# A change to a kernel

A Trainium2 kernel in raw Bass. Each change is traced through the code before it is run; then its result is given, and at the end why.

## The inputs

From the reference program:

~~~python
kernel_name = 'mk_flamingo_gated_d1_seqx_r8_4a3878'
~~~

The reference program's inputs, by name, type and shape:

~~~text
x: float32 [16, 128, 128]
ctx_1024: float32 [16, 128, 128]
g_xattn: float32 [1]
g_ffn: float32 [1]
L0_xattn_Wq: float32 [128, 128]
L0_xattn_bq: float32 [128]
L0_xattn_Wk: float32 [128, 128]
L0_xattn_bk: float32 [128]
L0_xattn_Wv: float32 [128, 128]
L0_xattn_bv: float32 [128]
L0_xattn_Wo: float32 [128, 128]
L0_xattn_bo: float32 [128]
L0_ffn_gate_w: float32 [128, 8]
L0_ffn_gate_b: float32 [8]
L0_ffn_w1: float32 [8, 128, 512]
L0_ffn_b1: float32 [8, 512]
L0_ffn_w2: float32 [8, 512, 128]
L0_ffn_b2: float32 [8, 128]
~~~

## The kernel

This version passes the check below. Parts that the changes do not touch are left out, as marked.

~~~python
import numpy as np
import concourse.bass as bass
from concourse import mybir
from contextlib import ExitStack
SEQS, QLEN, D = 16, 128, 128
HEADS, HD = 16, 8
EXPERTS, HID = 8, 512
TOKENS = SEQS * QLEN
P = 128
CHUNK = 4
CT = CHUNK * QLEN
CHUNKS = SEQS // CHUNK
HALF = SEQS // 2
PAIRS = HEADS // 2
TERMS = 6
SLOTS = 8
HALVES = 2
# ... lines 18 to 23 stand in the diff
VZ = 2 * VW
HC = HID // P
CAP = TOKENS + P
TILES = TOKENS // P + EXPERTS - 1
RW = 2 * D + 1
WROW = HID + HC * D + HC
# ... lines 30 to 40 stand in the diff
    i32, u32 = mybir.dt.int32, mybir.dt.uint32
    ALU, ACT, AX = mybir.AluOpType, mybir.ActivationFunctionType, mybir.AxisListType
    ds = bass.ds
    rows_dram = nc.dram_tensor("rows_dram", [EXPERTS * CAP + P, RW], fp32, kind="Internal").ap()
    with ExitStack() as ctx:
        def sb(name, shape, dt=fp32):
            return ctx.enter_context(nc.sbuf_tensor(name, shape, dt))
        def sem(name):
            return ctx.enter_context(nc.semaphore(name))
        packs = {n: sb(f"{n}_pack", [P, sum(w for _, w in fields)], dt)
                 for n, fields, dt in (("first", FIRST_PACK, fp32), ("value", VALUE_PACK, fp32), ("late", LATE_PACK, fp32), ("half", HALF_PACK, bf16),
                                       ("row", ROW_PACK, fp32))}
        def field(pack, fields, name):
            at = 0
            for n, w in fields:
                if n == name:
                    return packs[pack][:, at:at + w]
# ... lines 58 to 74 stand in the diff
        veps = sb("veps", [P, SEQS])
        nmean = sb("nmean", [P, SEQS])
# ... lines 77 to 83 stand in the diff
        qst, kst = stack["q"], stack["k"]
        vall = sb("vall", [P, SEQS, PAIRS, 2 * VZ])
        smax = [sb(f"smax{u}", [P, 2, PAIRS]) for u in range(2)]
        nmax = [sb(f"nmax{u}", [P, 2, 2, PAIRS], bf16) for u in range(2)]
        nmaxT = [sb(f"nmaxT{u}", [2 * HEADS, P], bf16) for u in range(2)]
        probs = [sb(f"probs{u}", [P, HALVES, 2, CHUNK, P]) for u in range(2)]
        oT = [sb(f"oT{u}", [P, HALVES, P]) for u in range(2)]
        rsum = sb("rsum", [P, PAIRS, 2])
# ... lines 92 to 102 stand in the diff
        ntiles, ends, adjust = (sb(n, [P, EXPERTS]) for n in ("ntiles", "ends", "adjust"))
        tab8 = sb("tab8", [P, EXPERTS, EXPERTS])
        past = sb("past", [P, TILES, EXPERTS])
# ... lines 106 to 108 left out
        pad_rows = sb("pad_rows", [1, EXPERTS], i32)
# ... lines 110 to 123 left out
        b2r = sb("b2r", [P, D])
        b2p = sb("b2p", [P, D], bf16)
        b2m = sb("b2m", [P, D], bf16)
        pick = sb("pick", [P, TILES], bf16)
        first_pair, second_pair, shifted_pair = (ctx.enter_context(nc.psum_tensor(f"pair{i}", [P, 2 * CT], fp32))
                                                 for i in range(3))
        act_bank, dve_bank = (ctx.enter_context(nc.psum_tensor(f"bank{i}", [P, CT], fp32)) for i in (6, 7))
        score_pair = (first_pair, second_pair)
        bank = [pair[:, k * CT:(k + 1) * CT] for pair in (first_pair, second_pair, shifted_pair) for k in range(2)]
        bank += [act_bank[:, :], dve_bank[:, :]]
        pv_out = act_bank[:, 0:HALVES * P].rearrange("p (t q) -> p t q", t=HALVES)
# ... lines 135 to 141 stand in the diff
        s_xin = [sem(f"x_{c}_loaded") for c in range(CHUNKS)]
        s_cin = [sem(f"ctx_{c}_loaded") for c in range(CHUNKS)]
        s_gates = sem("gates_ready")
        s_slots = sem("other_slots_filled")
        s_ones = sem("ones_ready")
# ... lines 147 to 152 stand in the diff
        s_xb = sem("x_plus_bias_ready")
        s_pool = sem("pool_own_order")
        s_xn = {e: sem(f"xn_ready_by_{e}") for e in ("act", "dve")}
        s_xt = sem("xn_transposed")
        s_xtc = sem("xnT_ready")
        s_proj = {n: sem(f"{n}_projected") for n in "kq"}
        s_high = {n: sem(f"{n}_high_part_ready") for n in "kq"}
        s_rest = {n: sem(f"{n}_rest_ready") for n in "kq"}
# ... lines 161 to 163 left out
        s_v = sem("v_projected")
# ... lines 165 to 173 left out
        s_exp = sem("probs_halves_ready")
# ... lines 175 to 178 left out
        s_ht = sem("heads_transposed")
        s_htc = sem("headsT_ready")
# ... lines 181 to 190 stand in the diff
        s_rank = sem("ranks_ready")
        s_routed = sem("routed_rows_ready")
        s_scat = sem("routed_rows_scattered")
        s_tab = sem("tile_table_ready")
        s_padrow = sem("pad_rows_ready")
# ... lines 196 to 199 left out
        s_b2 = sem("b2_split")
# ... lines 201 to 211 left out
            def after(self, ins):
                self.n += 1
                ins.then_inc(self.sem, 1)
                self.eng.wait_ge(self.sem, self.base + self.n)
            def loop(self, i, length, since):
                self.base, self.n = since + i * length, 0
        def wait(eng, s, value):
            if not (isinstance(value, int) and value <= 0):
                eng.wait_ge(s, value)
# ... lines 221 to 228 left out
        def pipeline(eng, items, first, ring, one_step, more=None):
# ... lines 230 to 236 left out
            for n in range(items, items + first):
                straight(n)
                if more:
# ... lines 240 to 254 stand in the diff
            pipeline(eng, TILES, EXPERTS_FIRST, R, one_step)
        def experts_straight(one_step):
# ... lines 257 to 262 left out
        def seq_of(n):
            return n // CHUNK, tok(n % CHUNK)
        def pads(eng, parity):
# ... lines 266 to 271 stand in the diff
            def load_x(c):
                sp.dma_start(x[:, chunk(c), :], io["x"][:, chunk(c), :]).then_inc(s_xin[c], 16)
# ... lines 274 to 276 left out
            sp.dma_start(ctxT[:, CT:2 * CT], io["ctxT"][:, CT:2 * CT]).then_inc(s_cin[1], 16)
# ... lines 278 to 329 left out
        def _(pool):
            order = Order(pool, s_pool)
            G = nc.gpsimd
            order.after(G.memset(power[:, :], -0.5))
            for c in range(CHUNKS):
# ... lines 335 to 340 stand in the diff
                order.after(G.tensor_copy(part[n][u][:, 1, :], rest[n][c % RESTS][:, :]))
                G.tensor_tensor(part[n][u][:, 2, :], rest[n][c % RESTS][:, :], part[n][u][:, 1, :], ALU.subtract)\
                 .then_inc(s_low[n], 1)
            def add_bias(c):
                if c == 0:
# ... lines 346 to 354 stand in the diff
                pool.wait_ge(s_mx, HALVES * (n + 1))
                wait(pool, s_mt, n - 1)
                order.after(G.tensor_copy(nmax[n % 2][:, :, 0, :], smax[n % 2][:, :, :]))
# ... lines 358 to 365 left out
                elif n == 3:
                    lower_parts("k", 3)
                elif n == 4:
# ... lines 369 to 384 stand in the diff
                    ap=tokens[t % R][:, :].bitcast(u32), axis=0), result[t % R], None,
                    bounds_check=TOKENS - 1, oob_is_err=False).then_inc(s_out[t % R], 16)
# ... lines 387 to 389 left out
        def _(act):
            act.dma_start(packs["first"][:, :], io["first"]).then_inc(s_first, 16)
# ... lines 392 to 404 left out
            def normalise(c):
                act.wait_ge(s_shift1, c + 1)
                act.wait_ge(s_xin[c], 16)
                for b in range(c * CHUNK, c * CHUNK + ACT_BLOCKS):
                    ins = nc.scalar.activation(xn[:, b, :], x[:, b, :], ACT.Identity, bias=shift[:, b:b + 1],
                                               scale=rstd[:, b:b + 1])
# ... lines 411 to 418 stand in the diff
                act.wait_ge(s_v, c + 1)
                for r in range(2):
                    at = r * (VZ + VW)
                    ins = nc.scalar.activation(
# ... lines 423 to 440 left out
            act.wait_ge(s_row, 16)
            nc.scalar.activation(gates[:, :], gate_in, ACT.Tanh).then_inc(s_gates, 1)
# ... lines 443 to 449 stand in the diff
                        if t == 0:
                            wait(act, s_pv, s - 1)
                        act.wait_ge(s_s2, HALVES * s + t + 1)
                        nc.scalar.activation(probs[s % 2][:, t].rearrange("p h g q -> p (h g q)"), shifted_pair[:, :], ACT.Exp,
                                             scale=HD ** -0.5).then_inc(s_exp, 1)
                    if t == 0:
                        if v is not None:
                            act.wait_ge(s_pv, v + 1)
                        if m is not None:
                            act.wait_ge(s_mt, m + 1)
                        if v is not None:
                            nc.scalar.activation(oT[v % 2][:, :, :], pv_out, ACT.Copy).then_inc(s_ot, 1)
                        if m is not None:
                            wait(act, s_mrow[m % 2], 16 * (m // 2))
                            nc.scalar.activation(nmaxT[m % 2][:, :], max_turned, ACT.Copy).then_inc(s_mtc, 1)
                if h is not None:
# ... lines 466 to 485 stand in the diff
                if t := item(0):
                    act.wait_ge(s_tt, t.no + 1)
                    wait(act, s_up, t.no - R + 1)
                    nc.scalar.activation(rowsT[t.u], bank[0][:, 0:P], ACT.Copy).then_inc(s_ttc, 1)
# ... lines 490 to 498 left out
        def _(dve):
# ... lines 500 to 506 left out
            def ln_stats(c, src):
                for b in range(c * CHUNK, (c + 1) * CHUNK):
                    ins = V.bn_stats(stats[:, b, :], src[:, b, :])
                order.after(ins)
                for b in range(c * CHUNK, (c + 1) * CHUNK):
                    ins = V.bn_aggr(mv[:, b, :], stats[:, b, :])
                order.after(ins)
            def first_stats(c):
                dve.wait_ge(s_xin[c], 16)
                ln_stats(c, x)
                V.tensor_scalar(nmean[:, chunk(c)], mv[:, chunk(c), 0], -1.0, None, ALU.mult)
# ... lines 518 to 530 stand in the diff
                    ins = V.tensor_scalar(xn[:, b, :], x[:, b, :], mv[:, b, 0:1], rstd[:, b:b + 1], ALU.subtract, ALU.mult)
                ins.then_inc(s_xn["dve"], 1)
            def take_rest(n, c):
                dve.wait_ge(s_high[n], c + 1)
                wait(dve, s_low[n], c - RESTS + 1)
# ... lines 536 to 559 left out
            take_rest("q", 3)
            dve.wait_ge(s_w, 16)
# ... lines 562 to 568 stand in the diff
                        if t == 0:
                            wait(dve, s_nm, q - 1)
                        dve.wait_ge(s_s1, HALVES * q + t + 1)
                        V.reduce_max(smax[q % 2][:, :, CHUNK * t:CHUNK * (t + 1)],
                                     score_pair[t][:, :].rearrange("p (h g k) -> p h g k", h=2, g=CHUNK), axis=AX.X)\
                         .then_inc(s_mx, 1)
                if o is not None:
                    dve.wait_ge(s_wo, o + 1)
                if v is not None:
                    dve.wait_ge(s_ott, v + 1)
                    V.reciprocal(rsum[:, :, :], turned[:, :, :, HD]).then_inc(s_rs, 1)
                    dve.wait_ge(s_rs, v + 1)
                    wait(dve, s_ht, v)
                    V.tensor_tensor(heads_out[:, :, :, :], turned[:, :, :, 0:HD],
                                    rsum[:, :, :].unsqueeze(3).to_broadcast([P, PAIRS, 2, HD]), ALU.mult).then_inc(s_norm, 1)
# ... lines 584 to 669 stand in the diff
            E88 = [P, EXPERTS, EXPERTS]
            order.after(V.tensor_tensor(tab8[:, :, :], upto, ntiles[:, :].unsqueeze(1).to_broadcast(E88), ALU.mult))
            order.after(V.reduce_sum(ends[:, :], tab8[:, :, :], axis=AX.X))
# ... lines 673 to 708 left out
        def _(pe):
# ... lines 710 to 716 left out
            for c in range(CHUNKS):
# ... lines 718 to 726 left out
                ins.then_inc(s_v, 1)
                for by in s_xn.values():
                    pe.wait_ge(by, c + 1)
                wait(pe, s_xtc, c - 1)
                for t in range(CHUNK):
                    ins = nc.tensor.transpose(bank[c % 2][:, t * P:(t + 1) * P], xn[:, c * CHUNK + t, :], ident)
# ... lines 733 to 746 stand in the diff
                        c, u = seq_of(s)
                        if s == 0 and t == 0:
                            pe.wait_ge(s_rest["k"], CHUNKS)
                        if t == 0:
                            pe.wait_ge(s_mrow[s % 2], 16 * (s // 2 + 1))
                        wait(pe, s_exp, HALVES * s + t)
# ... lines 753 to 758 left out
                    if q is not None:
# ... lines 760 to 763 left out
                        wait(pe, s_mx, HALVES * (q - 1) + t + 1)
                        for g in range(CHUNK * t, CHUNK * (t + 1)):
                            for hp in range(2):
                                at = CT * hp + P * (g % CHUNK)
# ... lines 768 to 773 stand in the diff
                        wait(pe, s_ot, v)
                        for half in range(HALVES):
                            for r in range(2):
                                for j in range(CHUNK):
                                    ins = M(pv_out[32 * j:32 * j + VZ, half, :], vall[:, v, CHUNK * half + j, VZ * r:VZ * (r + 1)],
# ... lines 779 to 789 left out
                if h is not None:
                    pe.wait_ge(s_mtc, min(h + LAG_HT - LAG_MT + 1, SEQS))
                    wait(pe, s_htc, h)
                    pe.wait_ge(s_norm, h + 1)
                    nc.tensor.transpose(heads_turned, heads_out[:, :, :, :].rearrange("p j r d -> p (j r d)"), ident)\
                      .then_inc(s_ht, 1)
                if o is not None:
# ... lines 797 to 844 stand in the diff
            def expert_step(item):
                if t := item(0):
                    pe.wait_ge(s_tile[t.u], 16 * (t.lap + 1))
                    wait(pe, s_ttc, t.no)
                    nc.tensor.transpose(bank[0][:, 0:P], rows[t.u][:, D:2 * D], ident).then_inc(s_tt, 1)
# ... lines 850 to 870 left out
def kernel(x, ctx_1024, g_xattn, g_ffn, L0_xattn_Wq, L0_xattn_bq, L0_xattn_Wk, L0_xattn_bk, L0_xattn_Wv, L0_xattn_bv,
# ... lines 872 to 882 left out
    spare = np.zeros((P, RW), f)
    spare[:, 2 * D] = np.full(P, TOKENS, np.int32).view(f)
    b2f, mine = np.zeros((P, D), f), np.full((P, 1), -1, f)
    for k in range(NPART):
# ... lines 887 to 892 stand in the diff
        "before": np.triu(np.ones((P, P)), 1).astype(ml_dtypes.bfloat16),
        "eights": np.tile((EXPERTS - e).astype(f), (P, 1)), "region": np.tile((e * CAP).astype(f), (P, 1)),
        "upto": np.tile((e[None, :] <= e[:, None]).astype(f).reshape(1, -1), (P, 1)),
        "tiles_no": np.tile(np.arange(TILES, dtype=f), (P, 1)),
# ... lines 897 to 919 left out
~~~

## The check

Each version is built for the chip and then run in the instruction-level simulator with its race detector on. The run must end, and the outputs must be finite and agree with the reference within bounds. A version can fail by a data race, a semaphore race, a deadlock, NaN or inf, wrong values, a read of memory that it has not written, or a refusal by the build. The simulator fills memory that was never written with NaN and refuses most reads of bytes that still belong to an earlier tile.

## Change 1, to the kernel above

~~~diff
--- before.py
+++ after.py
@@ -18,6 +18,8 @@
 ROWS = 64
 MAX_SLOT, MAX_STEP = 6, 32
 PARTS, RESTS = 3, 2
+DX = D + EXPERTS
+GROUPS = ((0, 8), (8, 12), (12, 16))
 ACT_BLOCKS = 2
 NPART = 3
 VW = HD + 1
@@ -30,11 +32,11 @@
 WARM = 10
 EPS = 1e-5
 FIRST_PACK = (("wk", D), ("bk", 1), ("wq", D), ("bq", 1), ("ident", P), ("bv", 1))
-LATE_PACK = (("wo", D), ("gate_w", EXPERTS), ("eights", EXPERTS), ("region", EXPERTS), ("upto", EXPERTS * EXPERTS),
+LATE_PACK = (("wo", D), ("wo_gate", EXPERTS), ("gate_w", EXPERTS), ("wo_turned", D), ("bo_col", 1), ("one_col", 1), ("eights", EXPERTS), ("region", EXPERTS), ("upto", EXPERTS * EXPERTS),
              ("tiles_no", TILES), ("token_no", SEQS), ("b2f", D), ("my_expert", 1), ("spare", RW))
 VALUE_PACK = (("wv", D),)
-HALF_PACK = (("identb", P), ("before", P))
-ROW_PACK = (("bo", D), ("gate_b", EXPERTS), ("gates", 2))
+HALF_PACK = (("identb", P), ("before", P), ("regionb", EXPERTS))
+ROW_PACK = (("bo", D), ("bo_gate", EXPERTS), ("gate_b", EXPERTS), ("gates", 2))
 TERM_PARTS = {"q": (0, 1, 2, 0, 1, 0), "k": (0, 0, 0, 1, 1, 2)}
 def build(nc, io):
     fp32, bf16 = mybir.dt.float32, mybir.dt.bfloat16
@@ -58,17 +60,21 @@
                 at += w
         wk, bk, wq, bq, ident, bv = (field("first", FIRST_PACK, n) for n, _ in FIRST_PACK)
         wv = field("value", VALUE_PACK, "wv")
-        (wo, gate_w, eights, region, upto, tiles_no, token_no, b2f, my_expert, spare) = (
+        (wo, wo_gate, gate_w, wo_turned, bo_col, one_col, eights, region, upto, tiles_no, token_no, b2f, my_expert, spare) = (
             field("late", LATE_PACK, n) for n, _ in LATE_PACK)
         upto = upto.rearrange("p (e f) -> p e f", e=EXPERTS)
         token_no = token_no.bitcast(i32)
-        identb, before = (field("half", HALF_PACK, n) for n, _ in HALF_PACK)
-        bo, gate_b, gate_in = (field("row", ROW_PACK, n) for n, _ in ROW_PACK)
+        identb, before, regionb = (field("half", HALF_PACK, n) for n, _ in HALF_PACK)
+        bo, bo_gate, gate_b, gate_in = (field("row", ROW_PACK, n) for n, _ in ROW_PACK)
+        wo_wide, bo_wide = packs["late"][:, 0:DX], packs["row"][:, 0:DX]
         gates = sb("gates", [P, 2])
+        gate_sum = sb("gate_sum", [P, EXPERTS])
         onesb = sb("onesb", [P, P], bf16)
-        x = sb("x", [P, SEQS, D])
+        x_wide = sb("x", [P, SEQS, DX])
+        x, x_gate = x_wide[:, :, 0:D], x_wide[:, :, D:DX]
         routed = sb("routed", [P, SEQS, RW])
         x1, xn = routed[:, :, 0:D], routed[:, :, D:2 * D]
+        x1_wide, x1_gate = routed[:, :, 0:DX], routed[:, :, D:DX]
         ctxT = sb("ctxT", [P, TOKENS])
         stats = sb("stats", [P, SEQS, 6])
         mv = sb("mv", [P, SEQS, 2])
@@ -77,7 +83,7 @@
         shift = sb("shift", [P, SEQS])
         rstd = sb("rstd", [P, SEQS])
         power = sb("power", [P, SEQS])
-        xnT = sb("xnT", [P, CT])
+        std = sb("std", [P, SEQS])
         rest = {n: [sb(f"{n}_rest{u}", [P, CT]) for u in range(RESTS)] for n in "kq"}
         part = {n: [sb(f"{n}_part{u}", [P, NPART, CT], bf16) for u in range(PARTS)] for n in "kq"}
         stack = {n: sb(f"{n}_stack", [P, CHUNKS, PAIRS, CT], bf16) for n in "qk"}
@@ -92,11 +98,11 @@
         heads_out = sb("heads_out", [P, PAIRS, 2, HD])
         headsT = sb("headsT", [P, P])
         E3 = [P, SEQS, EXPERTS]
-        logit, escore, score, score2, hit = (sb(n, E3) for n in ("logit", "escore", "score", "score2", "hit"))
-        chosen = sb("chosen", E3)
+        logit, escore, score, hit = (sb(n, E3) for n in ("logit", "escore", "score", "hit"))
         chosenb = sb("chosenb", [P, SEQS + 1, EXPERTS], bf16)
-        r1, r2, r3, r4 = (sb(f"r{k}", [P, SEQS]) for k in range(1, 5))
-        weight = sb("weight", [P, SEQS])
+        mean_step, top, first_no, second_no, esum, second, usable, final_no, alone = (
+            sb(n, [P, SEQS]) for n in ("mean_step", "top", "first_no", "second_no", "esum", "second", "usable", "final_no", "alone"))
+        weight, offset = sb("weight", [P, SEQS]), sb("offset", [P, SEQS])
         count = sb("count", [P, EXPERTS])
         rowpos = sb("rowpos", [P, SEQS], u32)
         ntiles_i = sb("ntiles_i", [P, EXPERTS], i32)
@@ -135,7 +141,9 @@
         heads_turned = act_bank[:, 256:384]
         max_turned = act_bank[0:2 * HEADS, 384:384 + P // 2].bitcast(bf16)
         pv_turned = dve_bank[:, 0:HALVES * P]
-        projected = dve_bank[:, 256:384]
+        projected = dve_bank[:, 256:256 + DX]
+        x_gate_out = dve_bank[:, 392:392 + CHUNK * EXPERTS]
+        gate_consts = dve_bank[:, 424:424 + 3 * EXPERTS]
         s_w = sem("late_pack_loaded")
         s_half = sem("half_pack_loaded")
         s_wv = sem("value_weights_loaded")
@@ -147,6 +155,7 @@
         s_spare = sem("spare_stored")
         s_rstd = sem("rstd_ready")
         s_shift1 = sem("row_shift_ready")
+        s_std = sem("deviation_ready")
         s_veps = sem("variance_plus_eps_ready")
         s_first = sem("first_weights_loaded")
         s_row = sem("row_vectors_loaded")
@@ -181,10 +190,11 @@
         s_wo = sem("output_projected")
         s_x1 = sem("x1_ready")
         s_rs = sem("sums_inverted")
-        s_rxn = sem("route_xn_ready")
-        s_rxt = sem("route_xn_transposed")
-        s_rxtc = sem("route_xnT_ready")
-        s_gate = sem("gate_product_ready")
+        s_xgate = sem("x_gate_products_ready")
+        s_xgatec = sem("x_gate_products_taken")
+        s_logit = sem("gate_logits_ready")
+        s_weight = sem("row_weights_ready")
+        s_rows = sem("weighted_rows_ready")
         s_shift = sem("gate_logits_shifted")
         s_gexp = sem("gate_exp_ready")
         s_oh = sem("choice_ready")
@@ -240,15 +250,15 @@
                     more(n - items)
         LAG_MT, LAG_S2, LAG_PV, LAG_HT, LAG_OUT = 1, 3, 4, 5, 6
         LAG_UP, LAG_DOWN = 1, 2
-        ROUTE_BANKS = (4, 7)
+        RANK_BANKS = (None, 0, 2)
         EXPERTS_FIRST = 11
         assert (TILES - EXPERTS_FIRST) % R == 0 and EXPERTS_FIRST >= LAG_DOWN + R - 1
-        def attention(one_step, more):
+        def attention(one_step):
             for n in range(SEQS + LAG_OUT):
-                one_step(lambda lag: n - lag if 0 <= n - lag < SEQS else None)
-                if n >= SEQS:
-                    more(n - SEQS)
-        TURNS, SECOND_STATS, SECOND_ROWS = {2: 0, 3: 1, 5: 2}, {0: 0, 1: 1, 3: 2}, {1: 0, 2: 1, 4: 2}
+                one_step(n, lambda lag: n - lag if 0 <= n - lag < SEQS else None)
+        LAST = CHUNKS - 1
+        STATS_STEP = {10: 0, 14: 1, 18: 2}
+        RANK_STEP = 18
         def chunk(c):
             return slice(c * CHUNK, (c + 1) * CHUNK)
         def experts(eng, one_step):
@@ -266,6 +276,15 @@
             for e in range(parity, EXPERTS, 2):
                 first = eng.value_load(pad_rows[0:1, e:e + 1], min_val=0, max_val=EXPERTS * CAP)
                 eng.dma_start(rows_dram[ds(first, P), :], spare).then_inc(s_pad, 16)
+        def wide(a, at):
+            return a[:, at].unsqueeze(2).to_broadcast([P, at.stop - at.start, EXPERTS])
+        def every(a, at):
+            return a.unsqueeze(1).to_broadcast([P, at.stop - at.start, EXPERTS])
+        def group_ranks(g):
+            first, end = GROUPS[g]
+            width = end - first + (end == SEQS)
+            out = dve_bank[:, 392:] if g == 0 else bank[RANK_BANKS[g]]
+            return out[:, 0:width * EXPERTS].rearrange("p (t e) -> p t e", e=EXPERTS)
         block = ctx.enter_context(nc.Block())
         @block.sync
         def _(sp):
@@ -335,6 +354,7 @@
                 pool.wait_ge(s_veps, c + 1)
                 order.after(G.tensor_tensor(rstd[:, chunk(c)], veps[:, chunk(c)], power[:, chunk(c)], ALU.pow))
                 G.tensor_tensor(shift[:, chunk(c)], nmean[:, chunk(c)], rstd[:, chunk(c)], ALU.mult).then_inc(s_shift1, 1)
+                G.tensor_tensor(std[:, chunk(c)], veps[:, chunk(c)], rstd[:, chunk(c)], ALU.mult).then_inc(s_std, 1)
             def lower_parts(n, c):
                 u = c % PARTS
                 pool.wait_ge(s_rest[n], c + 1)
@@ -346,9 +366,41 @@
                     pool.wait_ge(s_gates, 1)
                     pool.wait_ge(s_xn["act"], CHUNKS)
                     pool.wait_ge(s_xn["dve"], CHUNKS)
-                    order.after(G.tensor_tensor(bo, bo, gates[:, 0:1].to_broadcast([P, D]), ALU.mult))
-                G.tensor_tensor(x[:, chunk(c), :], x[:, chunk(c), :], bo.unsqueeze(1).to_broadcast([P, CHUNK, D]), ALU.add)\
-                 .then_inc(s_xb, 1)
+                pool.wait_ge(s_xgatec, c + 1)
+                if c == 0:
+                    order.after(G.tensor_tensor(bo_wide, bo_wide, gates[:, 0:1].to_broadcast([P, DX]), ALU.mult))
+                G.tensor_tensor(x_wide[:, chunk(c), :], x_wide[:, chunk(c), :], bo_wide.unsqueeze(1).to_broadcast([P, CHUNK, DX]),
+                                ALU.add).then_inc(s_xb, 1)
+            def invert_std(c):
+                pool.wait_ge(s_veps, CHUNKS + c + 1)
+                G.tensor_tensor(rstd[:, chunk(c)], veps[:, chunk(c)], power[:, chunk(c)], ALU.pow).then_inc(s_rstd, 1)
+                pool.wait_ge(s_rstd, c + 1)
+            def gate_logits(c):
+                at = chunk(c)
+                invert_std(c)
+                order.after(G.tensor_tensor(mean_step[:, at], nmean[:, at], mv[:, at, 0], ALU.add))
+                order.after(G.tensor_tensor(logit[:, at, :], wide(mean_step, at), every(gate_sum[:, :], at), ALU.mult))
+                order.after(G.tensor_tensor(logit[:, at, :], x1_gate[:, at, :], logit[:, at, :], ALU.subtract))
+                order.after(G.tensor_tensor(logit[:, at, :], logit[:, at, :], wide(rstd, at), ALU.mult))
+                G.tensor_tensor(logit[:, at, :], logit[:, at, :], every(gate_b, at), ALU.add).then_inc(s_logit, 1)
+            parts3 = [slice(32 * k, 32 * k + EXPERTS) for k in range(NPART)]
+            def split_b2():
+                order.after(G.tensor_copy(b2p[:, :], b2f))
+                order.after(G.tensor_tensor(b2r[:, :], b2f, b2p[:, :], ALU.subtract))
+                order.after(G.tensor_copy(b2m[:, :], b2r[:, :]))
+                order.after(G.tensor_copy(b2p[parts3[1], :], b2m[parts3[1], :]))
+                G.tensor_tensor(b2p[parts3[2], :], b2r[parts3[2], :], b2m[parts3[2], :], ALU.subtract).then_inc(s_b2, 1)
+            def weighted_rows(g):
+                first, end = GROUPS[g]
+                pool.wait_ge(s_weight, g + 1)
+                order.after(G.tensor_tensor(weight[:, first:end], weight[:, first:end], rstd[:, first:end], ALU.mult))
+                for b in range(first, end):
+                    ins = G.tensor_scalar(xn[:, b, :], x1[:, b, :], mv[:, b, 0:1], weight[:, b:b + 1], ALU.subtract, ALU.mult)
+                ins.then_inc(s_rows, end - first)
+            def scatter(first, end):
+                for t in range(first, end):
+                    pool.indirect_dma_start(rows_dram, bass.IndirectOffsetOnAxis(ap=rowpos[:, t:t + 1], axis=0),
+                                            routed[:, t, :], None).then_inc(s_scat, 16)
             lower_parts("k", 1)
             lower_parts("q", 1)
             for n in range(SEQS):
@@ -369,16 +421,25 @@
                     lower_parts("q", 3)
                 elif n < 8:
                     add_bias(n - 4)
-            pool.wait_ge(s_w, 16)
+                elif n == 8:
+                    pool.wait_ge(s_w, 16)
+                    split_b2()
+                elif n == 11:
+                    gate_logits(0)
             pool.dma_start(rows_dram[EXPERTS * CAP:EXPERTS * CAP + P, :], spare).then_inc(s_spare, 16)
-            for c in range(CHUNKS):
-                pool.wait_ge(s_veps, CHUNKS + c + 1)
-                G.tensor_tensor(rstd[:, chunk(c)], veps[:, chunk(c)], power[:, chunk(c)], ALU.pow).then_inc(s_rstd, 1)
-            for c in range(CHUNKS):
-                pool.wait_ge(s_routed, c + 1)
-                for t in range(c * CHUNK, (c + 1) * CHUNK):
-                    pool.indirect_dma_start(rows_dram, bass.IndirectOffsetOnAxis(ap=rowpos[:, t:t + 1], axis=0),
-                                            routed[:, t, :], None).then_inc(s_scat, 16)
+            gate_logits(1)
+            weighted_rows(0)
+            pool.wait_ge(s_rows, GROUPS[0][1])
+            pool.wait_ge(s_routed, 1)
+            scatter(0, 2)
+            invert_std(2)
+            scatter(2, GROUPS[0][1])
+            invert_std(LAST)
+            for g in range(1, len(GROUPS)):
+                pool.wait_ge(s_routed, g + 1)
+                for t in range(*GROUPS[g]):
+                    pool.wait_ge(s_rows, t + 1)
+                    scatter(t, t + 1)
             for t in range(TILES):
                 pool.wait_ge(s_res, t + 1)
                 pool.indirect_dma_start(io["out"], bass.IndirectOffsetOnAxis(
@@ -411,8 +472,8 @@
                 ins.then_inc(s_xn["act"], 1)
             def turn_out(c):
                 act.wait_ge(s_xt, c + 1)
-                wait(act, s_proj["q"], c)
-                nc.scalar.activation(xnT[:, :], bank[c % 2], ACT.Copy).then_inc(s_xtc, 1)
+                act.wait_ge(s_v, c + 1)
+                nc.scalar.activation(ctxT[:, c * CT:(c + 1) * CT], bank[c % 2], ACT.Copy).then_inc(s_xtc, 1)
             def values(c):
                 if c == 0:
                     act.wait_ge(s_ones, 1)
@@ -443,7 +504,7 @@
             act.wait_ge(s_rest["q"], CHUNKS)
             act.wait_ge(s_w, 16)
             nc.scalar.activation(pv_out, spare[:, 0:P].unsqueeze(1).to_broadcast([P, HALVES, P]), ACT.Copy).then_inc(s_vc, 1)
-            def one_step(item):
+            def one_step(n, item):
                 m, s, v, h = item(LAG_MT), item(LAG_S2), item(LAG_PV), item(LAG_HT)
                 for t in range(HALVES):
                     if s is not None:
@@ -466,20 +527,23 @@
                     act.wait_ge(s_ht, h + 1)
                     wait(act, s_wo, h)
                     nc.scalar.activation(headsT[:, :], heads_turned, ACT.Identity, bias=bv).then_inc(s_htc, 1)
-            def turned(c):
-                act.wait_ge(s_rxt, c + 1)
-                nc.scalar.activation(ctxT[:, c * CT:(c + 1) * CT], bank[c][:, :], ACT.Copy).then_inc(s_rxtc, 1)
-            def more(n):
-                if n in TURNS:
-                    turned(TURNS[n])
-            attention(one_step, more)
-            def gate_exp(h):
-                half = slice(h * HALF, (h + 1) * HALF)
-                act.wait_ge(s_shift, h + 1)
-                nc.scalar.activation(escore[:, half, :], logit[:, half, :], ACT.Exp).then_inc(s_gexp, 1)
-            turned(CHUNKS - 1)
-            gate_exp(0)
+                if n == SEQS:
+                    gate_exp(0)
+            def gate_exp(g):
+                first, end = GROUPS[g]
+                act.wait_ge(s_shift, g + 1)
+                nc.scalar.activation(escore[:, first:end, :], logit[:, first:end, :], ACT.Exp).then_inc(s_gexp, 1)
+            def weighted_rows(g):
+                act.wait_ge(s_weight, g + 1)
+                for b in range(*GROUPS[g]):
+                    nc.scalar.activation(xn[:, b, :], x1[:, b, :], ACT.Identity, bias=offset[:, b:b + 1], scale=weight[:, b:b + 1])\
+                      .then_inc(s_rows, 1)
+            attention(one_step)
+            attention(one_step)
             gate_exp(1)
+            gate_exp(2)
+            weighted_rows(1)
+            weighted_rows(2)
             act.wait_ge(s_padrow, 1)
             pads(act, 1)
             def expert_step(item):
@@ -518,13 +582,14 @@
                 V.tensor_scalar(veps[:, chunk(c)], mv[:, chunk(c), 1], EPS, None, ALU.add).then_inc(s_veps, 1)
             def second_stats(c):
                 dve.wait_ge(s_x1, CHUNK * (c + 1))
-                ln_stats(c, x1)
+                if c < LAST:
+                    ln_stats(c, x1)
+                else:
+                    order.after(V.bn_stats(stats[:, SEQS - 1, :], x1[:, SEQS - 1, :]))
+                    for b in range(c * CHUNK, SEQS):
+                        ins = V.bn_aggr(mv[:, b, :], stats[:, b, :])
+                    order.after(ins)
                 V.tensor_scalar(veps[:, chunk(c)], mv[:, chunk(c), 1], EPS, None, ALU.add).then_inc(s_veps, 1)
-            def second_rows(c):
-                dve.wait_ge(s_rstd, c + 1)
-                for b in range(c * CHUNK, (c + 1) * CHUNK):
-                    ins = V.tensor_scalar(xn[:, b, :], x1[:, b, :], mv[:, b, 0:1], rstd[:, b:b + 1], ALU.subtract, ALU.mult)
-                ins.then_inc(s_rxn, 1)
             def first_rows(c):
                 dve.wait_ge(s_shift1, c + 1)
                 for b in range(c * CHUNK + ACT_BLOCKS, (c + 1) * CHUNK):
@@ -562,7 +627,7 @@
             V.tensor_copy(routed[:, :, 2 * D:RW].bitcast(i32).rearrange("p t o -> p (t o)"), token_no)
             dve.wait_ge(s_gates, 1)
             turned = pv_turned.rearrange("p (j w) -> p j w", w=32)[:, :, 0:VZ].rearrange("p j (r d) -> p j r d", r=2)
-            def one_step(item):
+            def one_step(n, item):
                 q, v, o = item(0), item(LAG_PV), item(LAG_OUT)
                 if q is not None:
                     for t in range(HALVES):
@@ -584,86 +649,109 @@
                 if o is not None:
                     if o % CHUNK == 0:
                         dve.wait_ge(s_xb, o // CHUNK + 1)
-                    V.scalar_tensor_tensor(out=x1[:, o, :], in0=projected, scalar=gates[:, 0:1], in1=x[:, o, :],
+                    V.scalar_tensor_tensor(out=x1_wide[:, o, :], in0=projected, scalar=gates[:, 0:1], in1=x_wide[:, o, :],
                                            op0=ALU.mult, op1=ALU.add).then_inc(s_x1, 1)
-            def more(n):
-                if n in SECOND_STATS:
-                    second_stats(SECOND_STATS[n])
-                if n in SECOND_ROWS:
-                    second_rows(SECOND_ROWS[n])
-            E8 = [P, HALF, EXPERTS]
-            def halves(h):
-                half = slice(h * HALF, (h + 1) * HALF)
-                return [a[:, half, :] for a in (logit, escore, score, score2, hit, chosen)], [a[:, half] for a in (r1, r2, r3, r4)]
-            def wide(a):
-                return a.unsqueeze(2).to_broadcast(E8)
-            def all_rows(a):
-                return a.unsqueeze(1).to_broadcast(E8)
-            def shift_logits(h):
-                (logit_, *_), (r1_, *_) = halves(h)
-                dve.wait_ge(s_gate, h + 1)
-                order.after(V.tensor_tensor(logit_, bank[ROUTE_BANKS[h]][:, 0:HALF * EXPERTS].rearrange(
-                    "p (t e) -> p t e", t=HALF), all_rows(gate_b), ALU.add))
-                order.after(V.reduce_max(r1_, logit_, axis=AX.X))
-                V.tensor_tensor(logit_, logit_, wide(r1_), ALU.subtract).then_inc(s_shift, 1)
-            def best(h):
-                (_, escore_, score_, _, hit_, _), (r1_, r2_, _, _) = halves(h)
-                dve.wait_ge(s_gexp, h + 1)
-                order.after(V.reduce_sum(r1_, escore_, axis=AX.X))
-                order.after(V.reciprocal(r2_, r1_))
-                order.after(V.tensor_tensor(score_, escore_, wide(r2_), ALU.mult))
-                order.after(V.reduce_max(r1_, score_, axis=AX.X))
-                order.after(V.tensor_tensor(hit_, score_, wide(r1_), ALU.is_equal))
-                order.after(V.tensor_tensor(hit_, hit_, all_rows(eights), ALU.mult))
-                order.after(V.reduce_max(r2_, hit_, axis=AX.X))
-                order.after(V.tensor_tensor(hit_, all_rows(eights), wide(r2_), ALU.is_equal))
-            def choose(h):
-                (_, _, score_, score2_, hit_, chosen_), (r1_, r2_, r3_, r4_) = halves(h)
-                half = slice(h * HALF, (h + 1) * HALF)
-                order.after(V.scalar_tensor_tensor(out=score2_, in0=hit_, scalar=-2.0, in1=score_, op0=ALU.mult, op1=ALU.add))
-                order.after(V.reduce_max(r3_, score2_, axis=AX.X))
-                order.after(V.tensor_tensor(hit_, score2_, wide(r3_), ALU.is_equal))
-                order.after(V.tensor_tensor(hit_, hit_, all_rows(eights), ALU.mult))
-                order.after(V.reduce_max(r4_, hit_, axis=AX.X))
-                order.after(V.tensor_tensor(r4_, r4_, r2_, ALU.subtract))
-                order.after(V.tensor_scalar(r4_, r4_, 0.0, None, ALU.min))
-                order.after(V.scalar_tensor_tensor(out=r4_, in0=r3_, scalar=0.0, in1=r4_, op0=ALU.is_gt, op1=ALU.mult))
-                order.after(V.tensor_tensor(r2_, r2_, r4_, ALU.add))
-                order.after(V.tensor_tensor(chosen_, all_rows(eights), wide(r2_), ALU.is_equal))
-                V.tensor_copy(chosenb[:, half, :], chosen_).then_inc(s_oh, 1)
-                order.after(V.tensor_tensor(hit_, chosen_, score_, ALU.mult))
-                order.after(V.reduce_sum(weight[:, half], hit_, axis=AX.X))
-                weigh(2 * h)
-                dve.wait_ge(s_rank, h + 1)
-                ranks = bank[ROUTE_BANKS[h]][:, 256:256 + (HALF + 1) * EXPERTS].rearrange("p (t e) -> p t e", e=EXPERTS)
-                order.after(V.tensor_tensor(hit_, ranks[:, 0:HALF, :], all_rows(region), ALU.add))
-                if h == 1:
-                    V.tensor_tensor(pad_rows[:, :], region[0:1, :], ranks[0:1, HALF, :], ALU.add).then_inc(s_padrow, 1)
-                    V.tensor_copy(count[:, :], ranks[:, HALF, :])
-                order.after(V.tensor_tensor(hit_, hit_, chosen_, ALU.mult))
-                order.after(V.reduce_sum(r1_, hit_, axis=AX.X))
-                V.tensor_copy(rowpos[:, half], r1_).then_inc(s_routed, 1)
-                weigh(2 * h + 1).then_inc(s_routed, 1)
-            def weigh(c):
-                dve.wait_ge(s_rxt, c + 1)
-                return V.tensor_tensor(xn[:, chunk(c), :], xn[:, chunk(c), :],
-                                       weight[:, chunk(c)].unsqueeze(2).to_broadcast([P, CHUNK, D]), ALU.mult)
-            attention(one_step, more)
-            second_stats(CHUNKS - 1)
-            second_rows(CHUNKS - 1)
-            shift_logits(0)
-            best(0)
-            choose(0)
-            parts3 = [slice(32 * k, 32 * k + EXPERTS) for k in range(NPART)]
-            order.after(V.tensor_copy(b2p[:, :], b2f))
-            order.after(V.tensor_tensor(b2r[:, :], b2f, b2p[:, :], ALU.subtract))
-            order.after(V.tensor_copy(b2m[:, :], b2r[:, :]))
-            V.tensor_copy(b2p[parts3[1], :], b2m[parts3[1], :])
-            V.tensor_tensor(b2p[parts3[2], :], b2r[parts3[2], :], b2m[parts3[2], :], ALU.subtract).then_inc(s_b2, 1)
-            shift_logits(1)
-            best(1)
-            choose(1)
-            dve.wait_ge(s_routed, CHUNKS)
+                if q is not None and q < CHUNKS:
+                    gate_products(q)
+                if n == RANK_STEP:
+                    row_places(0)
+                if n in STATS_STEP:
+                    second_stats(STATS_STEP[n])
+                if n == SEQS:
+                    shift_logits(0)
+                    first_choice(0)
+                elif n == SEQS + 1:
+                    second_choice(0)
+                    row_weights(0)
+                elif n == SEQS + 3:
+                    gate_logits(2)
+                    shift_logits(1)
+                elif n == SEQS + 4:
+                    first_choice(1)
+                if o is not None and LAST * CHUNK <= o < SEQS - 1:
+                    dve.wait_ge(s_x1, o + 1)
+                    order.after(V.bn_stats(stats[:, o, :], x1[:, o, :]))
+            def gate_products(c):
+                at = chunk(c)
+                dve.wait_ge(s_xgate, c + 1)
+                dve.wait_ge(s_std, c + 1)
+                if c == 0:
+                    V.tensor_copy(wo_gate, gate_consts[:, 0:EXPERTS])
+                    V.tensor_copy(gate_sum[:, :], gate_consts[:, EXPERTS:2 * EXPERTS])
+                    V.tensor_copy(bo_gate, gate_consts[:, 2 * EXPERTS:3 * EXPERTS])
+                V.tensor_tensor(x_gate[:, at, :], x_gate_out.rearrange("p (t e) -> p t e", e=EXPERTS), wide(std, at), ALU.mult)\
+                 .then_inc(s_xgatec, 1)
+            def gate_logits(c):
+                at = chunk(c)
+                order.after(V.tensor_tensor(mean_step[:, at], nmean[:, at], mv[:, at, 0], ALU.add))
+                order.after(V.tensor_tensor(logit[:, at, :], wide(mean_step, at), every(gate_sum[:, :], at), ALU.mult))
+                order.after(V.tensor_tensor(logit[:, at, :], x1_gate[:, at, :], logit[:, at, :], ALU.subtract))
+                dve.wait_ge(s_rstd, c + 1)
+                order.after(V.tensor_tensor(logit[:, at, :], logit[:, at, :], wide(rstd, at), ALU.mult))
+                order.after(V.tensor_tensor(logit[:, at, :], logit[:, at, :], every(gate_b, at), ALU.add))
+            def shift_logits(g):
+                at = slice(*GROUPS[g])
+                if g == 0:
+                    dve.wait_ge(s_logit, 2)
+                order.after(V.reduce_max(top[:, at], logit[:, at, :], axis=AX.X))
+                V.tensor_tensor(logit[:, at, :], logit[:, at, :], wide(top, at), ALU.subtract).then_inc(s_shift, 1)
+            def first_choice(g):
+                at = slice(*GROUPS[g])
+                dve.wait_ge(s_shift, g + 1)
+                order.after(V.scalar_tensor_tensor(out=hit[:, at, :], in0=logit[:, at, :], scalar=0.0, in1=every(eights, at),
+                                                   op0=ALU.is_equal, op1=ALU.mult))
+                order.after(V.reduce_max(first_no[:, at], hit[:, at, :], axis=AX.X))
+                order.after(V.tensor_tensor(hit[:, at, :], every(eights, at), wide(first_no, at), ALU.is_equal))
+            def second_choice(g):
+                at = slice(*GROUPS[g])
+                dve.wait_ge(s_gexp, g + 1)
+                order.after(V.scalar_tensor_tensor(out=score[:, at, :], in0=hit[:, at, :], scalar=-2.0, in1=escore[:, at, :],
+                                                   op0=ALU.mult, op1=ALU.add))
+                order.after(V.reduce_max(second[:, at], score[:, at, :], axis=AX.X))
+                order.after(V.tensor_tensor(hit[:, at, :], score[:, at, :], wide(second, at), ALU.is_equal))
+                V.tensor_scalar(usable[:, at], second[:, at], 0.0, None, ALU.is_gt)
+                order.after(V.tensor_tensor(hit[:, at, :], hit[:, at, :], every(eights, at), ALU.mult))
+                order.after(V.reduce_max(second_no[:, at], hit[:, at, :], axis=AX.X))
+                order.after(V.scalar_tensor_tensor(out=final_no[:, at], in0=second_no[:, at], scalar=-9.0, in1=usable[:, at],
+                                                   op0=ALU.add, op1=ALU.mult))
+                order.after(V.scalar_tensor_tensor(out=final_no[:, at], in0=final_no[:, at], scalar=9.0, in1=first_no[:, at],
+                                                   op0=ALU.add, op1=ALU.min))
+                V.tensor_tensor(chosenb[:, at, :], every(eights, at), wide(final_no, at), ALU.is_equal).then_inc(s_oh, 1)
+            def row_weights(g):
+                at = slice(*GROUPS[g])
+                order.after(V.reduce_sum(esum[:, at], escore[:, at, :], axis=AX.X))
+                V.tensor_tensor(alone[:, at], final_no[:, at], first_no[:, at], ALU.is_equal)
+                order.after(V.reciprocal(esum[:, at], esum[:, at]))
+                V.tensor_tensor(second[:, at], second[:, at], esum[:, at], ALU.mult)
+                order.after(V.tensor_tensor(alone[:, at], alone[:, at], esum[:, at], ALU.mult))
+                if g == 0:
+                    V.tensor_tensor(weight[:, at], alone[:, at], second[:, at], ALU.max).then_inc(s_weight, 1)
+                else:
+                    order.after(V.tensor_tensor(weight[:, at], alone[:, at], second[:, at], ALU.max))
+                    order.after(V.tensor_tensor(weight[:, at], weight[:, at], rstd[:, at], ALU.mult))
+                    V.scalar_tensor_tensor(out=offset[:, at], in0=mv[:, at, 0], scalar=-1.0, in1=weight[:, at],
+                                           op0=ALU.mult, op1=ALU.mult).then_inc(s_weight, 1)
+            def row_places(g):
+                first, end = GROUPS[g]
+                at, ranks = slice(first, end), group_ranks(g)
+                dve.wait_ge(s_rank, g + 1)
+                dve.wait_ge(s_oh, g + 1)
+                order.after(V.tensor_tensor(hit[:, at, :], ranks[:, 0:end - first, :], chosenb[:, at, :], ALU.mult))
+                V.reduce_sum(rowpos[:, at], hit[:, at, :], axis=AX.X).then_inc(s_routed, 1)
+                if end == SEQS:
+                    V.tensor_copy(pad_rows[:, :], ranks[0:1, CHUNK, :]).then_inc(s_padrow, 1)
+                    order.after(V.tensor_tensor(count[:, :], ranks[:, CHUNK, :], region, ALU.subtract))
+            attention(one_step)
+            second_stats(LAST)
+            second_choice(1)
+            row_weights(1)
+            gate_logits(LAST)
+            shift_logits(2)
+            first_choice(2)
+            row_places(1)
+            second_choice(2)
+            row_weights(2)
+            row_places(2)
             order.after(V.tensor_scalar(ntiles_i[:, :], count[:, :], float(P - 1), None, ALU.add))
             order.after(V.tensor_scalar(ntiles_i[:, :], ntiles_i[:, :], 7, None, ALU.arith_shift_right))
             order.after(V.tensor_copy(ntiles[:, :], ntiles_i[:, :]))
@@ -733,14 +821,14 @@
                 ins.then_inc(s_xt, 1)
                 pe.wait_ge(s_xtc, c + 1)
                 wait(pe, s_rest["q"], c - 1)
-                M(bank[6 + c % 2], wq, xnT[:, :], start=True, stop=True).then_inc(s_proj["q"], 1)
+                M(bank[6 + c % 2], wq, ctxT[:, c * CT:(c + 1) * CT], start=True, stop=True).then_inc(s_proj["q"], 1)
             pe.wait_ge(s_ones, 2)
             pe.wait_ge(s_vc, CHUNKS)
             pe.wait_ge(s_slots, ALL_SLOTS)
             pe.wait_ge(s_half, 16)
             def rows64(hp):
                 return slice(ROWS * hp, ROWS * (hp + 1))
-            def one_step(item):
+            def one_step(n, item):
                 q, m, s, v, h, o = (item(lag) for lag in (0, LAG_MT, LAG_S2, LAG_PV, LAG_HT, LAG_OUT))
                 for t in range(HALVES):
                     if s is not None:
@@ -768,6 +856,8 @@
                                 ins = M(score_pair[t][:, at:at + P], qst[rows64(hp), c, g, u], kst[rows64(hp), c, g, u],
                                         start=True, stop=True)
                         ins.then_inc(s_s1, 1)
+                        if t == 1 and q < CHUNKS:
+                            gate_products(q)
                     if t == 0 and v is not None:
                         pe.wait_ge(s_exp, HALVES * (v + 1))
                         wait(pe, s_htc, v - 1)
@@ -797,48 +887,49 @@
                     pe.wait_ge(s_htc, o + 1)
                     wait(pe, s_norm, min(o + LAG_OUT - LAG_PV, SEQS))
                     wait(pe, s_x1, o)
-                    M(projected, headsT[:, :], wo, start=True, stop=True).then_inc(s_wo, 1)
+                    if n == RANK_STEP + 1:
+                        pe.wait_ge(s_routed, 1)
+                    M(projected, headsT[:, :], wo_wide, start=True, stop=True).then_inc(s_wo, 1)
+                if n == RANK_STEP:
+                    rank(0)
                 if v is not None:
                     wait(pe, s_norm, v)
                     wait(pe, s_x1, v - (LAG_OUT - LAG_PV))
+                    if v == 0:
+                        pe.wait_ge(s_xgatec, CHUNKS)
                     for half in range(HALVES):
                         ins = nc.tensor.transpose(pv_turned[:, half * P:(half + 1) * P], oT[v % 2][:, half, :], ident)
                     ins.then_inc(s_ott, 1)
-            def turn(c):
-                pe.wait_ge(s_rxn, c + 1)
+            def gate_products(c):
+                if c == 0:
+                    pe.wait_ge(s_w, 16)
+                    pe.wait_ge(s_rest["q"], CHUNKS)
+                    for k, weights in enumerate((wo_turned, one_col.to_broadcast([P, P]), bo_col.to_broadcast([P, P]))):
+                        M(gate_consts[:, k * EXPERTS:(k + 1) * EXPERTS], weights, gate_w, start=True, stop=True)
+                wait(pe, s_xgatec, c)
                 for t in range(CHUNK):
-                    ins = nc.tensor.transpose(bank[c][:, t * P:(t + 1) * P], xn[:, c * CHUNK + t, :], ident)
-                ins.then_inc(s_rxt, 1)
-            def gate(h):
-                pe.wait_ge(s_exp, HALVES * SEQS)
-                pe.wait_ge(s_x1, SEQS)
-                for b in range(h * HALF, (h + 1) * HALF):
-                    if b % CHUNK == 0:
-                        pe.wait_ge(s_rxtc, b // CHUNK + 1)
-                    k = b - h * HALF
-                    ins = M(bank[ROUTE_BANKS[h]][:, k * EXPERTS:(k + 1) * EXPERTS], ctxT[:, b * P:(b + 1) * P], gate_w,
-                            start=True, stop=True)
-                ins.then_inc(s_gate, 1)
-            def rank(h):
-                pe.wait_ge(s_oh, h + 1)
-                width = HALF + h
-                ranks = bank[ROUTE_BANKS[h]][:, 256:256 + width * EXPERTS].rearrange("p (t e) -> p t e", e=EXPERTS)
-                earlier = SEQS if h else HALF - 1
-                M(ranks, before, chosenb[:, h * HALF:h * HALF + width, :], start=True, stop=False)
-                for b in range(earlier):
-                    k = max(b + 1 - h * HALF, 0)
+                    b = c * CHUNK + t
+                    ins = M(x_gate_out[:, t * EXPERTS:(t + 1) * EXPERTS], ctxT[:, b * P:(b + 1) * P], gate_w, start=True, stop=True)
+                ins.then_inc(s_xgate, 1)
+            def rank(g):
+                first, end = GROUPS[g]
+                ranks, width = group_ranks(g), end - first + (end == SEQS)
+                wait(pe, s_oh, g)
+                M(ranks, onesb[:, :], regionb.unsqueeze(1).to_broadcast([P, width, EXPERTS]), start=True, stop=False)
+                for b in range(first):
+                    M(ranks, onesb[:, :], chosenb[:, b:b + 1, :].to_broadcast([P, width, EXPERTS]), start=False, stop=False)
+                pe.wait_ge(s_oh, g + 1)
+                M(ranks, before, chosenb[:, first:first + width, :], start=False, stop=False)
+                last = first + width - 2
+                for b in range(first, last + 1):
+                    k = b + 1 - first
                     ins = M(ranks[:, k:, :], onesb[:, :], chosenb[:, b:b + 1, :].to_broadcast([P, width - k, EXPERTS]),
-                            start=False, stop=b == earlier - 1)
+                            start=False, stop=b == last)
                 ins.then_inc(s_rank, 1)
-            def more(n):
-                if n in TURNS:
-                    turn(TURNS[n])
-            attention(one_step, more)
-            gate(0)
-            turn(CHUNKS - 1)
-            rank(0)
-            gate(1)
+            attention(one_step)
+            pe.wait_ge(s_exp, HALVES * SEQS)
             rank(1)
+            rank(2)
             pe.wait_ge(s_tab, 1)
             pe.wait_ge(s_wexp, 16 * EXPERTS)
             pe.wait_ge(s_b2, 1)
@@ -887,6 +978,9 @@
         b2f[32 * k:32 * k + EXPERTS], mine[32 * k:32 * k + EXPERTS, 0] = a["b2"], e
     values = {
         "wq": by_parity(a["wq"]).T, "wk": by_parity(a["wk"]).T, "wv": a["wv"].T, "wo": a["wo"].T,
+        "wo_turned": a["wo"], "bo_col": a["bo"][:, None], "one_col": np.ones((P, 1), f),
+        "wo_gate": np.zeros((P, EXPERTS), f), "bo_gate": np.zeros((1, EXPERTS), f),
+        "regionb": np.tile((e * (CAP // P)).astype(f), (P, 1)).astype(ml_dtypes.bfloat16),
         "bq": by_parity(a["bq"]), "bk": by_parity(a["bk"]), "bv": a["bv"][:, None], "bo": a["bo"][None],
         "gates": np.concatenate([a["gx"], a["gf"]])[None], "gate_w": a["gw"], "gate_b": a["gb"][None],
         "b2f": b2f, "my_expert": mine, "ident": np.eye(P, dtype=f), "identb": np.eye(P, dtype=ml_dtypes.bfloat16),
~~~

### Trace

1. The diff, hunk by hunk.
 - Constants: `DX` = 136, `GROUPS` = (0,8), (8,12), (12,16); the packs gain `wo_gate`, `wo_turned`, `bo_col`, `one_col`, `regionb`, `bo_gate`.
 - Views: `x_wide`, `x1_wide`, `wo_wide`, `bo_wide`. `xnT` goes, `std` comes, and the routing buffers are renamed.
 - Bank 7: `projected` takes 256:392, `x_gate_out` 392:424, `gate_consts` 424:448.
 - Semaphores: the `s_rxn`, `s_rxt`, `s_rxtc` and `s_gate` family goes. `s_std`, `s_xgate`, `s_xgatec`, `s_logit`, `s_weight`, `s_rows` come.
 - Helpers: `attention` takes one function; rank banks are bank 7, then 0 and 2.
 - Pool: `std`, wide bias, `gate_logits`, `split_b2`, `weighted_rows`, scatters by group.
 - ACT: turned rows go to `ctxT`, `gate_exp` by group, `weighted_rows`, and two `attention(one_step)` lines in a row.
 - DVE: `gate_products`, group choices, wide x1.
 - PE: `gate_products`, wide projection, `rank` by group.
 - Host: values for the new fields.

2. Bank 7 widths. `projected` ends at 392. `x_gate_out` holds 4*8 = 32 columns, ending at 424. `gate_consts` holds 24, ending at 448. Rank group 0 holds 8*8 = 64, columns 392:456. All lie inside 512. Groups 1 and 2 need 32 and 40 columns.

3. Does `gate_products` on PE collide with DVE in bank 7? At c = 0 PE waits `s_rest["q"]` at CHUNKS, so DVE has finished with the projected q chunks. At c = 1 `wait(pe, s_xgatec, c)` requires DVE's previous read. The first `pv_turned` transpose waits `pe.wait_ge(s_xgatec, CHUNKS)`. DVE has three const copies before the multiply that increments; they run on one queue and read the same bank, and the Trainium skill (VectorE page) says a next op that is not held can start early. The first later overwrite of those columns is `rank(0)`, much later and behind DVE `order.after` waits. Closed.

4. Does `rank(0)` collide with DVE's projected read? At PE n = 18 the order is: o = 12 waits `s_norm` and `s_x1` >= 12, matmul, `rank(0)`, then the transposes that raise `s_ott`. DVE at n = 18 waits `s_wo` 13, then `s_ott` 15, then normalises and only afterwards reads `projected`. So DVE touches bank 7 only after `rank(0)`. At n = 19 PE waits `s_routed` >= 1, incremented by `row_places(0)`. Closed by `dve.wait_ge(s_ott, v + 1)` and that wait.

5. `regionb` holds 17e. The ones matmul over 128 partitions gives 2176e = e*CAP. 17*7 = 119 is exact in bf16. The accumulation begins with `start=True` over the whole range of the group, and later matmuls add. Closed.

6. Who writes the new reads? `wo_gate`, `gate_sum` and `bo_gate` are written by DVE at c = 0; Pool waits `s_xgatec` before scaling `bo_wide`, and the first wide projection comes at n = 6, after PE waited `s_xgatec` at n = 4. `x_gate` is written by DVE per chunk before Pool's add. `x1_gate` lies on columns of `xn`, whose first use ended with the transposes. Closed.

7. `gate_exp(0)` at ACT n = 16 waits `s_shift` 1. DVE gets there after `s_logit` 2, from Pool's `gate_logits(0)` and `(1)`; the second needs `s_veps` 6, raised by `second_stats(1)` at DVE n = 14. No cycle.

8. The two consecutive ACT lines. PE and DVE each call `attention(one_step)` once. ACT calls it twice, so 22 steps are issued again. Does the second pass block? Step n = 1 has m = 0: `s_mt` >= 1 is met, and the `s_mrow` value is 0. Step n = 3 has s = 0: `s_s2` >= 1 is met. A middle trip, n = 10, has s = 7 and h = 5: all counts it waits for are already met. The last trip, n = 21, has no item for ACT. Nothing blocks, so this is not a deadlock. Every activation is executed again with waits that order nothing new.

9. What does the second pass write that another engine may be reading? `nmaxT`: the row DMAs were awaited by PE before s = 14 and 15, and ACT saw `s_s2` after that. `probs` and `oT`: PE's last reads come before the `s_ht` = 16 that ACT waited for at n = 20. Those are ordered. Reads of banks 4, 5 and 6: ranks use 7, 0 and 2, so there is no collision there.

10. `headsT`. In the first pass h = 15 (n = 20) waits `s_wo` >= 15, writes, and raises `s_htc` to 16. PE at n = 21, o = 15, executes `M(projected, headsT[:, :], wo_wide, ...)`, raising `s_wo` to 16. In the second pass ACT at n = 5 has h = 0: `act.wait_ge(s_ht, 1)`, `wait(act, s_wo, 0)` which emits nothing, then it writes `headsT[:, :]`. Does some other wait of steps 0 to 5 imply `s_wo` = 16? `s_mt` >= 1 to 5, `s_s2` up to 6 and `s_pv` up to 2 are all old counts. None follows the o = 15 matmul. A write by ACT and a read by PE of the same bytes are unordered. The data happens to be that of h = 15 again, but the Trainium skill's architecture page calls unsynced concurrent access to the same memory a real hazard; equal values do not order it.

11. `s_gexp`. The second pass at n = 16 calls `gate_exp(0)` again, making `s_gexp` 2 before `gate_exp(1)` is issued. DVE `second_choice(1)` waits `s_gexp` >= 2 and reads `escore[:, 8:12, :]`, which ACT writes only after steps 17 to 21. On every schedule that wait is met by the wrong increment, so DVE can read bytes never written, unordered with the later `gate_exp(1)` write: a second race, and NaN if it were allowed to run on. Increments come from one in-order engine, so this is a miscount rather than competing increments.

12. Remaining places. `second_stats(LAST)` takes bn_stats for rows 12 to 14 in the loop and 15 afterwards; complete. `weighted_rows` raises `s_rows` by 8 and then by 1 each; the Pool waits of 9 to 16 match ACT's order. Scatters total 16, as before.

13. Weighing. The design of the change holds at the bank 7 sharing and the new gate columns. The doubled ACT `attention(one_step)` does not. Its `headsT` write at second-pass step 5 is unordered against PE's last projection; the early `s_gexp` follows with a read of `escore` racing its write. NaN or an unwritten read ranks below, as it is met later. The forecast is a data race.

Verdict before the run: it fails with a data race (chance of passing: 3 in 100).

### Result

The version was refused by the build.

~~~text
ValueError: Not accumulating in float32! This might be a precision bug. Fix or silence `with nc.allow_low_precision(reason=...):`
  line 744, in _: attention(one_step)
  line 258, in attention: one_step(n, lambda lag: n - lag if 0 <= n - lag < SEQS else None)
  line 657, in one_step: row_places(0)
  line 740, in row_places: V.reduce_sum(rowpos[:, at], hit[:, at, :], axis=AX.X).then_inc(s_routed, 1)
~~~

## Trying a fix

The message refuses `V.reduce_sum(rowpos[:, at], hit[:, at, :], axis=AX.X)` at its line 740, reached from `row_places(0)` at its line 657: the sum is not accumulated in float32. `rowpos` is declared `u32`, while `hit` is fp32. The old `choose` reduced into fp32 `r1_` and then copied to `rowpos`; the change merged both steps. The repair here supplies an fp32 sum and a separate conversion. `top[:, at]` serves: its last use is the subtraction in `shift_logits`, already awaited through `s_shift`, and each group has its own columns. No other printed reduction writes a non-fp32 tensor. Behind the refusal lies the doubled ACT `attention(one_step)` of trace steps 10 and 11: a late `headsT` write, and `s_gexp` reaching 2 early. One call must go, to match PE and DVE.

~~~diff
--- before.py
+++ after.py
@@ -540,5 +540,4 @@
                       .then_inc(s_rows, 1)
             attention(one_step)
-            attention(one_step)
             gate_exp(1)
             gate_exp(2)
@@ -738,5 +737,6 @@
                 dve.wait_ge(s_oh, g + 1)
                 order.after(V.tensor_tensor(hit[:, at, :], ranks[:, 0:end - first, :], chosenb[:, at, :], ALU.mult))
-                V.reduce_sum(rowpos[:, at], hit[:, at, :], axis=AX.X).then_inc(s_routed, 1)
+                order.after(V.reduce_sum(top[:, at], hit[:, at, :], axis=AX.X))
+                V.tensor_copy(rowpos[:, at], top[:, at]).then_inc(s_routed, 1)
                 if end == SEQS:
                     V.tensor_copy(pad_rows[:, :], ranks[0:1, CHUNK, :]).then_inc(s_padrow, 1)
~~~

The reduction now ends in fp32, and an awaited copy converts whole row numbers, all far below 2^24. `s_routed` still rises once per group, now from the copy. No buffer or semaphore is added; DVE's own order count grows by one per group. With one ACT pass, `s_gexp` rises once per group and each `headsT` write precedes its projection. The remaining risk is a further fault in the large rewrite, since the build stopped before any simulation. A pass is more likely than not. Chance of passing: 80 in 100.

The patched version failed with a data race.

~~~text
RaceCondition: Serialization hazard (Pool instruction with Q7 core 0 reading SBUF partitions 64-79 then Pool instruction with Q7 core 4 reading SBUF partitions 64-79): the earlier instruction is Pool instruction #58 and engine Pool is only synchronized with Pool instructions through #57 when the current instruction issues; two Q7 cores both reading, or both writing, the same 16 SBUF partitions at the same time can corrupt data and hang the Pool engine (seen on trn2 hardware). Make the Pool engine wait for the earlier instruction's completion before it issues the current one.
Earlier instruction:
I-656 :  PL TensorTensor wait:S[pool_own_order]>=25 out=[dt.bfloat16@b2p_set+8192:[[128, 8], [1, 128]]] in=[dt.float32@b2r_set+8192:[[128, 8], [1, 128]], dt.bfloat16@b2m_set+8192:[[128, 8], [1, 128]]] op=AluOpType.subtract  update:S[b2_split]++1
Current instruction:
[cut]
~~~

### A second try, on top of the first

The first try held for the refusal, which is gone: the build ended and the run reached a fault behind it. The message names Pool instruction #58, with core 0 reading partitions 64-79, then core 4 reading them; the text of the later instruction is cut. #58 is the last line of the `split_b2` that the change moved to Pool: its operands start at `parts3[2]`, partition 64, so core 0 serves partitions that core 4 serves in an instruction starting at partition 0. It raises only `s_b2`, which Pool never awaits; the next printed Pool work, at `n` = 9, awaits `s_mx`. The preceding `parts3[1]` copy is already in `order.after`. Pool must await #58 before issuing more; `s_b2` reaches 1 with exactly that instruction, so a wait there suffices and PE's signal stays.

~~~diff
--- before.py
+++ after.py
@@ -391,4 +391,5 @@
                 order.after(G.tensor_copy(b2p[parts3[1], :], b2m[parts3[1], :]))
                 G.tensor_tensor(b2p[parts3[2], :], b2r[parts3[2], :], b2m[parts3[2], :], ALU.subtract).then_inc(s_b2, 1)
+                pool.wait_ge(s_b2, 1)
             def weighted_rows(g):
                 first, end = GROUPS[g]
~~~

The wait puts completion of the partition 64 subtraction before every later Pool instruction, so cores 0 and 4 cannot overlap there. The only producer of `s_b2` is issued just before the wait and depends on nothing later, so no deadlock arises. The other printed Pool compute operands start at partition 0. The race stopped the run around `n` = 8, so the routing part of the change is still unproved; its counts trace through cleanly, which favours a pass. Chance of passing: 77 in 100.

The patched version passed the check.

The pass confirms the three hunks together. None was tested alone, so the run does not prove that removing the second ACT `attention(one_step)` was needed, and the patched version was not run on a chip. The patch cures both reported faults. It gives up the single-instruction reduction into `rowpos` and Pool's chance to issue on before its last `b2p` subtraction completes. The later instruction of the race message is cut, so its start at partition 0 is inferred from core 4 reading partitions 64-79. The last forecast's "The other printed Pool compute operands start at partition 0" is false: the `parts3[1]` copy starts at partition 32, but `order.after` awaits it.

## Why change 1 failed

The change makes `V.reduce_sum` write straight into `rowpos`, which is `u32`. The builder's message says that this sum does not accumulate in float32 and names `nc.allow_low_precision` as the way to silence the refusal. Before the change the sum stayed in fp32 `r1_`, and `V.tensor_copy(rowpos[:, half], r1_)` made the conversion.

The second fault is one of Pool order. A Pool compute instruction counts its Q7 cores from the start partition of its operand, so two instructions with different starts can put two cores on the same 16 partitions. The Trainium skill's GPSIMD page says that consecutive Pool instructions are no barrier between the cores; a wait on the earlier one's semaphore orders them. Before the change these lines ran on DVE, which has no Q7 cores, so the hazard did not exist there. The added Pool wait supplies the order that the move had left out.

On a chip. The build refuses this version, so no program exists and nothing reaches a chip.

The trace in hindsight. No step visited `row_places` as an instruction. Step 4 used it only for `s_routed`, and step 6, on new reads, never looked at output dtypes. The removed pair of reduction and copy beside the new single `reduce_sum(rowpos[:, at], ...)`, with `u32` in the declaration, showed a reduction moved onto an integer tile. The check's own list names a refusal by the build.

Step 13 ranked run-time races without asking whether the build would finish. Step 1 listed `split_b2` among Pool's work, and no later step followed its operands at partitions 32 and 64; that move held a race of its own, which the build's refusal hid.

The doubled ACT `attention(one_step)` of steps 8 to 11 is printed, and the patched version removes one of the two. The `headsT` and `s_gexp` findings follow from the code, but no run reported them. Step 11's "on every schedule" holds for the count: ACT issues in order, so the increment that takes `s_gexp` to 2 is always that of the repeated `gate_exp(0)`, before `gate_exp(1)` is issued.

To carry over. When a change merges a float32 reduction and its conversion into one instruction, look up the declared dtype of the new output, since this builder refused an add reduction into uint32 made outside `nc.allow_low_precision`; do this before tracing any run-time order. When it moves work to Pool, compare the start partitions of Pool's compute instructions, and where two with different starts can put two cores on the same 16 partitions, look for a wait on the earlier one before the later is issued.
